# A change to a kernel

A Trainium2 kernel in raw Bass. Each change is traced through the code before it is run; then its result is given, and at the end why.

## The inputs

From the reference program:

~~~python
kernel_name = 'mk_cond_resid_d4_seqx_r4_d2e8c6'
~~~

The reference program's inputs, by name, type and shape:

~~~text
x: float32 [64, 64, 1024]
itok_B_0_15: int32 [64]
itok_B_0_2: int32 [64]
itok_B_0_7: int32 [64]
L0_cond_weights: float32 [16, 64, 64]
L1_cond_W: float32 [1024, 1024]
L1_cond_lora_A: float32 [5, 1024, 32]
L1_cond_lora_B_w: float32 [1024, 32]
L2_cond_weight: float32 [16, 1024, 1024]
L3_cond_W: float32 [1024, 1024]
L3_cond_Wr: float32 [8, 1024]
L3_cond_A: float32 [8, 16, 1024]
L3_cond_B: float32 [8, 1024, 16]
~~~

## The kernel

This version passes the check below. Parts that the changes do not touch are left out, as marked.

~~~python
from contextlib import ExitStack
import concourse.bass as bass
from concourse import mybir
ALU = mybir.AluOpType
ACT = mybir.ActivationFunctionType
F32 = mybir.dt.float32
F32R = mybir.dt.float32r
F16 = mybir.dt.float16
BF16 = mybir.dt.bfloat16
I32 = mybir.dt.int32
U32 = mybir.dt.uint32
X = mybir.AxisListType.X
ABSMAX = bass.bass_isa.ReduceOp.absmax
P = 128
EXPONENT = 0x7F800000
HI, LO = 0, 1
PASSES = [(HI, HI), (HI, LO), (LO, HI)]
TOP = 14
MEAN = 10
XTOP = TOP - MEAN
SCALE_MAX = 2.0 ** 60
WCHUNK = 2048
def cond_stack_kernel(nc, x, ids, W0, W1, A1, B1, W2, W3, A3, B3, shape_consts, out):
    B, C, D = x.shape
    NT = B * C // P
    K = D // P
    R1 = B1.shape[0]
    NL = A1.shape[2] // R1
    N1 = A1.shape[2]
    NE = A3.shape[2] - P
    N3 = A3.shape[2]
    RE = P // NE
    NA = W2.shape[0]
    WN = K * D
    BANK = 512
    HALVES = D // BANK
    assert 2 * C == P and NT * 2 == B and B >= 4 * NA
    with ExitStack() as ctx:
        def sb(name, shape, dt):
            return ctx.enter_context(nc.sbuf_tensor(name, shape, dt))
        def ps(name, shape, dt):
            return ctx.enter_context(nc.psum_tensor(name, shape, dt))
        def sem(name):
            return ctx.enter_context(nc.semaphore(name))
        w1 = sb("w1", [P, 2, WN], F16)
        w3 = sb("w3", [P, 2, WN], F16)
        w2 = sb("w2", [P, 2 * 2 * WN], F16)
# ... lines 48 to 55 stand in the diff
        parts = sb("parts", [P, 2, D], F16)
        xT = [sb(f"x{n}T", [P, 2, K, P], F16) for n in (1, 2, 3)]
        identh = sb("identh", [P, P], F16)
        consts = sb("consts", [P, P + B + 1], F32)
        ident, iotar, iotac = consts[:, 0:P], consts[0:B, P:P + B], consts[0:B, P + B:P + B + 1]
        iotae = consts[:, P:P + NE]
        ones = sb("ones", [1, P], F32)
        rowmax = sb("rowmax", [P, 3], F32)
        expo = sb("expo", [P, 3], F32)
        flip = sb("flip", [P, 3], F32)
# ... lines 66 to 82 stand in the diff
        c1 = sb("c1", [P, 1], F32)
        c3 = sb("c3", [P, 1], F32)
# ... lines 85 to 92 stand in the diff
        topf = sb("topf", [P, 8], F32)
        nmax = sb("nmax", [P, 1], F32)
# ... lines 95 to 102 stand in the diff
            at, scratch_end[0] = scratch_end[0], scratch_end[0] + cols
            assert scratch_end[0] <= D
            return scratch[0:rows, at:at + cols].bitcast(dt)
# ... lines 106 to 111 left out
        before = in_parts(B, B)
# ... lines 113 to 137 left out
        a1raw = over_w3_f32[:, 0:K * N1]
        a3raw = over_w3_f32[:, WCHUNK:WCHUNK + K * N3]
        w1raw = w2[:, 2 * WN:4 * WN].bitcast(F32)
        b1raw = xT[1][0:3 * R1].rearrange("p a k n -> p (a k n)").bitcast(F32)
        b3raw = xT[2][:, :, :, :].rearrange("p a k n -> p (a k n)").bitcast(F32)
        psY = ps("psY", [P, D], F32)
        psZ = ps("psZ", [P, D], F32)
# ... lines 145 to 151 stand in the diff
        same_ready, counted, order_ready, ordered = (
            sem(n) for n in ("same_ready", "counted", "order_ready", "ordered"))
        batch_ready, onecol_ready = sem("batch_ready"), sem("onecol_ready")
        b1_loaded, b3_loaded = sem("b1_loaded"), sem("b3_loaded")
        a_loaded = [sem("a1_loaded"), sem("a3_loaded")]
# ... lines 157 to 166 left out
        wmax_ready = sem("wmax_ready")
        wall_ready = sem("wall_ready")
        wrow_done, wrowmax_ready, wcast_done = sem("wrow_done"), sem("wrowmax_ready"), sem("wcast_done")
        wscale_ready = sem("wscale_ready")
        tmax_ready, trow_done, trowmax_ready, tcast_done = (
            sem(n) for n in ("tmax_ready", "trow_done", "trowmax_ready", "tcast_done"))
# ... lines 173 to 179 stand in the diff
        wprep_chain = sem("wprep_chain")
        tile_whi = sem("tile_whi")
        tile_wlo = sem("tile_wlo")
# ... lines 183 to 186 left out
        scale_ready = [sem(f"scale{n}_ready") for n in (1, 2, 3)]
        lo_ready = [sem(f"lo{n}_ready") for n in (1, 2, 3)]
        hi_ready = [sem(f"hi{n}_ready") for n in (1, 2, 3)]
        xT_done = [sem(f"x{n}T_done") for n in (1, 2, 3)]
        xT_ready = [sem(f"x{n}T_ready") for n in (1, 2, 3)]
        low_masked, low_ready, lowT_copied = sem("low_masked"), sem("low_ready"), sem("lowT_copied")
        top_ready, exp_ready, hg_ready, hgT_copied = (
            sem(n) for n in ("top_ready", "exp_ready", "hg_ready", "hgT_copied"))
        out_ready = sem("out_ready")
        bound_ready = [sem(f"bound{n}_ready") for n in (1, 2, 3)]
        scale_chain = [sem(f"scale{n}_chain") for n in (1, 2, 3)]
# ... lines 198 to 203 left out
        NCHUNK = WN // WCHUNK
        AT_A1, AT_W1, AT_E, AT_A3, AT_W3 = range(5)
        BY_TENSOR = 5
        UNITS = NCHUNK
# ... lines 208 to 222 left out
        def xT_of(n, u):
            return xT[0] if n == 2 and is_last(u) else xT[n]
        def on_tensor(n, u):
            return isinstance(u, int) and (u == 0 or n == 0 and u == 1 or n == 2 and is_last(u))
        def unscale_of(n, u):
            column = 3 if n == 2 and is_last(u) else n
            return unscale[:, column:column + 1]
# ... lines 230 to 236 stand in the diff
            def load_x(u, batch_of):
                if not (isinstance(u, int) and u == 0):
                    sp.wait_ge(x_ready[0], u)
                for h in range(2):
                    b = batch_of(h)
                    rows = slice(h * C, h * C + C)
                    sp.dma_start(xin[rows, :], x[bass.ds(b, 1)].rearrange("b c d -> (b c) d")
                                 ).then_inc(x_loaded, 16)
            def load_w0(u, adapter_of):
                for h in range(2):
                    rows = slice(h * C, h * C + C)
# ... lines 248 to 252 left out
            def transpose_parts(n, u):
                sp.wait_ge(hi_ready[n], u + 1)
                sp.wait_ge(lo_ready[n], u + 1)
                sp.sem_inc(transpose_due, 1)
# ... lines 257 to 264 left out
            def load_w3():
                for c in range(NCHUNK):
                    cols = slice(c * WCHUNK, c * WCHUNK + WCHUNK)
                    sp.wait_ge(whi_ready, c + 1)
                    sp.wait_ge(wlo_ready, c + 1)
                    sp.dma_start(w1raw[:, cols], W3[:, cols]).then_inc(w1_loaded[c], 16)
            def store(u):
                sp.wait_ge(out_ready, u + 1)
                for h in range(2):
                    b = sp.value_load(batch[0:1, bass.ds(2 * u + h, 1)], min_val=0, max_val=B - 1)
                    sp.dma_start(out[bass.ds(b, 1)].rearrange("b c d -> (b c) d"), x3_of(u)[h * C:h * C + C, :]
                                 ).then_inc(stored, 16)
            for n in range(3):
# ... lines 278 to 284 stand in the diff
            load_w1(0)
            load_w1(1)
            sp.wait_ge(batch_ready, 2)
# ... lines 288 to 301 stand in the diff
            store(0)
            with sp.Fori(2, NT - 1) as t:
                tile_loads(t + 1)
# ... lines 305 to 311 left out
            store(NT - 1)
            sp.wait_ge(stored, 32 * NT)
        @block.gpsimd
# ... lines 315 to 324 stand in the diff
                second, prior, _ = new_adapter(pool, t, 1)
                with pool.If(second > 0):
                    over_partitions(at_adapter(prior))
        @block.scalar
        def _(act):
            def high_parts(chunks, src, dst, n, scale_ap, done):
                for c in chunks:
                    at, m = c * WCHUNK, min(n, c * WCHUNK + WCHUNK)
                    nc.scalar.activation(dst(at, m), src[:, at:m], ACT.Copy, scale=scale_ap).then_inc(done, 1)
            def bound_chunk(c, src, n, loaded, over, column, adds=1):
                at, m = c * WCHUNK, min(n, c * WCHUNK + WCHUNK)
                act.wait_ge(*loaded)
                nc.scalar.activation(over[:, 0:m - at], src[:, at:m], ACT.Abs, accum_out=partmax[:, column:column + 1]
                                     ).then_inc(partmax_ready, adds)
            def bound_adapter(prior, over, chunks):
                i = at_adapter(prior)
                for c in chunks:
                    if c == 0:
                        act.wait_ge(wscale_ready, i)
                    else:
                        act.wait_ge(partmax_ready, i * UNITS + c)
                    bound_chunk(c, raw, WN, raw_chunks(prior)[c], over, c)
                act.drain()
# ... lines 348 to 350 left out
            def high_adapter(prior, slot, chunks):
                act.wait_ge(wscale_ready, at_adapter(prior) + 1)
                high_chunks(slot, chunks)
            def high_first_adapter(chunks):
                act.wait_ge(wscale_ready, AT_E + 1)
# ... lines 356 to 362 left out
            def row_bound(n, u):
                act.wait_ge(x_ready[n], u + 1)
                over = xT_of(n, u)[:, HI].rearrange("p k n -> p (k n)").bitcast(BF16)
                nc.scalar.activation(over, (x1, x2, x3_of(u))[n], ACT.Abs, scale=2.0 ** -MEAN,
                                     accum_out=rowmax[:, n:n + 1]).then_inc(bound_ready[n], 1)
# ... lines 368 to 374 left out
            def copy_transposed(n, u):
                act.wait_ge(xT_done[n], 2 if is_last(u) else u + 1)
                nc.scalar.copy(xT_of(n, u)[:, HI], psT[:, HI])
                nc.scalar.copy(xT_of(n, u)[:, LO], psT[:, LO]).then_inc(xT_ready[n], 16)
            def copy_high_transposed(n, u):
                act.wait_ge(xT_done[n], u + 1)
                nc.scalar.copy(xT[n][:, HI], psT[:, HI]).then_inc(xT_ready[n], 8)
            def load_adapter(prior, a):
                for c in range(NCHUNK):
                    cols = slice(c * WCHUNK, c * WCHUNK + WCHUNK)
                    act.wait_ge(whi_ready, split_before(prior) - NCHUNK + c + 1)
                    act.wait_ge(wlo_ready, split_before(prior) - NCHUNK + c + 1)
                    act.dma_start(raw[:, cols], W2[bass.ds(a, 1)].rearrange("a p n -> (a p) n")[:, cols]
                                  ).then_inc(raw_loaded[c], 16)
            def adapter_id(u, which):
# ... lines 390 to 399 stand in the diff
            def second_adapter(u):
# ... lines 401 to 407 stand in the diff
                act.wait_ge(wscale_ready, AT_W1 + 1)
                high_parts(chunks, w1raw, lambda c, m: w1[:, HI, c:m], WN, wscale[:, W1_:W1_ + 1], whi_ready)
            def high_w3(chunks):
                act.wait_ge(wscale_ready, AT_W3 + 1)
                high_parts(chunks, w1raw, lambda c, m: w3[:, HI, c:m], WN, wscale[:, W3_:W3_ + 1], fixed_hi)
            def high_small(i, raw_i, dst, n, column):
                act.wait_ge(wscale_ready, i + 1)
# ... lines 415 to 422 stand in the diff
            bound_w1(2)
            bound_w1(3)
            high_part(0, 0)
# ... lines 426 to 431 stand in the diff
            high_part(1, 0)
            high_first_adapter([0])
            copy_high_transposed(1, 0)
            high_first_adapter([1, 2])
# ... lines 436 to 448 stand in the diff
            high_w3([1])
            copy_transposed(2, 0)
            high_w3([2])
            copy_lowT(1)
            high_w3([3])
            act.wait_ge(fixed_lo, SMALL_CHUNKS + NCHUNK)
# ... lines 455 to 498 left out
        def _(dve):
            def scale_from(maxima, e, f, chain, base):
                nc.vector.tensor_scalar(f.bitcast(I32), maxima.bitcast(I32), EXPONENT, EXPONENT,
                                        ALU.bitwise_and, ALU.bitwise_xor).then_inc(chain, 1)
                nc.vector.tensor_scalar(e.bitcast(I32), maxima.bitcast(I32), EXPONENT, None,
                                        ALU.bitwise_and).then_inc(chain, 1)
                dve.wait_ge(chain, base + 2)
            WLINKS = 4
# ... lines 507 to 534 stand in the diff
                    weight_scale_of(at_adapter(prior), psU[:, CAST_AT:CAST_AT + 1], slot + SLOT)
                    adapter_low(prior, slot, [0])
            def second_scale(prior, slot):
                weight_max(at_adapter(prior), 0)
                dve.wait_ge(wall_ready, prior)
                weight_scale_of(at_adapter(prior), wall[:, 0:1], slot + SLOT)
            def low_parts(i, src, hi, lo, n, scale_ap, hi_done, hi_base, lo_done, chunks):
                dve.wait_ge(wprep_chain, i * WLINKS + WLINKS)
                dve.wait_ge(wscale_ready, i + 1)
                for j in chunks:
                    c, m = j * WCHUNK, min(n, j * WCHUNK + WCHUNK)
                    dve.wait_ge(hi_done, hi_base + j + 1)
                    nc.vector.scalar_tensor_tensor(out=lo(c, m), in0=src[:, c:m], scalar=scale_ap, in1=hi(c, m),
                                                   op0=ALU.mult, op1=ALU.subtract).then_inc(lo_done, 1)
# ... lines 549 to 560 left out
            ROWLINKS, UNSCALELINKS = 2, 2
# ... lines 562 to 570 left out
            def row_scale(n, u):
                base = u * ROWLINKS
# ... lines 573 to 575 left out
                nc.vector.tensor_scalar(scale[:, n:n + 1], f, 2.0 ** (XTOP - 1), SCALE_MAX,
                                        ALU.mult, ALU.min).then_inc(scale_ready[n], 1)
# ... lines 578 to 580 left out
            def row_unscale(n, u):
                base = u * UNSCALELINKS
                if n == 1:
                    nc.vector.tensor_tensor(w2inv[:, 0:1], winvtop[:, SLOT:SLOT + 1], notslot[:, bass.ds(u, 1)],
                                            ALU.mult).then_inc(unscale_chain, 1)
                    dve.wait_ge(unscale_chain, base + 1)
                    nc.vector.scalar_tensor_tensor(out=w2inv[:, 1:2], in0=winvtop[:, SLOT + 1:SLOT + 2],
                                                   scalar=tok[:, 2, bass.ds(u, 1)], in1=w2inv[:, 0:1],
                                                   op0=ALU.mult, op1=ALU.add).then_inc(unscale_chain, 1)
                    dve.wait_ge(unscale_chain, base + 2)
                by = (winvtop[:, W1_:W1_ + 1], w2inv[:, 1:2], winvtop[:, W3_:W3_ + 1])[n]
                nc.vector.tensor_scalar(unscale_of(n, u), expo[:, n:n + 1], 2.0 ** XTOP / SCALE_MAX, by,
                                        ALU.max, ALU.mult).then_inc(unscale_ready[n], 1)
            def split_low(n, u):
                src = rows_of(n, u)
                if n != 1 and not (isinstance(u, int) and u == 0):
                    row_unscale(n, u)
                if n == 2:
                    nc.vector.tensor_scalar(inv3[:, :], expo[:, n:n + 1], 2.0 ** XTOP / SCALE_MAX,
                                            winvtop[:, A3_:A3_ + 1], ALU.max, ALU.mult).then_inc(inv3_ready, 1)
# ... lines 601 to 611 left out
            def add_x2(u):
                dve.wait_ge(l1_done, u + 1)
                dve.wait_ge(unscale_ready[0], u + 1)
                nc.vector.scalar_tensor_tensor(out=x2, in0=psY[:, :], scalar=unscale[:, 0:1], in1=x1,
                                               op0=ALU.mult, op1=ALU.add).then_inc(x_ready[1], 1)
# ... lines 617 to 619 left out
            def add_x3(u, first):
# ... lines 621 to 624 left out
                nc.vector.scalar_tensor_tensor(out=x3_of(u), in0=psZ[:, :], scalar=unscale[:, 1:2], in1=x2,
                                               op0=ALU.mult, op1=ALU.add).then_inc(x_ready[2], 1)
            def make_out(u):
                dve.wait_ge(l3_done, u + 1)
                dve.wait_ge(unscale_ready[2], u + 1)
                nc.vector.scalar_tensor_tensor(out=x3_of(u), in0=psY[:, :], scalar=unscale_of(2, u), in1=x3_of(u),
                                               op0=ALU.mult, op1=ALU.add).then_inc(out_ready, 1)
            def make_low(u):
                dve.wait_ge(la1_done, u + 1)
                nc.vector.scalar_tensor_tensor(
                    out=lowm[:, :, :], in0=psS[:, 0:N1].rearrange("p (l r) -> p r l", l=NL), scalar=c1[:, 0:1],
                    in1=lmask[:, bass.ds(u, 1), :].to_broadcast([P, R1, NL]),
                    op0=ALU.mult, op1=ALU.mult).then_inc(low_masked, 1)
                dve.wait_ge(low_masked, u + 1)
                nc.vector.tensor_reduce(low[:, :], lowm[:, :, :], X, ALU.add).then_inc(low_chain, 1)
                dve.wait_ge(low_chain, u * 2 + 1)
# ... lines 641 to 647 stand in the diff
                choose_experts(u)
                weigh_experts(u)
                gate_rows(u)
            def choose_experts(u):
                base = u * GLINKS
                nc.vector.tensor_scalar(lbias[:, :], iotae, tok[:, 1, bass.ds(u, 1)], 5.0, ALU.is_equal, ALU.mult
                                        ).then_inc(gate_chain, 1)
                dve.wait_ge(gate_chain, base + 1)
                dve.wait_ge(la3_done, u + 1)
                dve.wait_ge(inv3_ready, u + 1)
                nc.vector.scalar_tensor_tensor(out=logits[:, :], in0=psS[:, P:N3], scalar=inv3[:, 0:1],
                                               in1=lbias[:, :],
                                               op0=ALU.mult, op1=ALU.add).then_inc(gate_chain, 1)
                dve.drain()
                nc.vector.max(top8[:, :], logits[:, :]).then_inc(gate_chain, 1)
                dve.wait_ge(gate_chain, base + 3)
                nc.vector.tensor_scalar(nmax[:, :], top8[:, 0:1], -1.0, None, ALU.mult).then_inc(top_ready, 1)
                nc.vector.max_index(topi[:, :], top8[:, :], logits[:, :]).then_inc(gate_chain, 1)
                dve.wait_ge(gate_chain, base + 4)
                nc.vector.tensor_copy(topf[:, :], topi[:, :]).then_inc(gate_chain, 1)
            def weigh_experts(u):
                base = u * GLINKS
                dve.wait_ge(exp_ready, u + 1)
                nc.vector.tensor_scalar(g[:, 1:2], g[:, 0:1], 1.0, None, ALU.add).then_inc(gate_chain, 1)
                dve.wait_ge(gate_chain, base + 6)
                nc.vector.reciprocal(g[:, 2:3], g[:, 1:2]).then_inc(gate_chain, 1)
                dve.wait_ge(gate_chain, base + 7)
# ... lines 675 to 678 left out
                dve.wait_ge(gate_chain, base + 9)
                nc.vector.tensor_scalar(gates[:, 1, :], iotae, topf[:, 1:2], g[:, 3:4], ALU.is_equal, ALU.mult
                                        ).then_inc(gate_chain, 1)
                dve.wait_ge(gate_chain, base + 10)
                nc.vector.scalar_tensor_tensor(out=gates[:, 0, :], in0=gates[:, 0, :], scalar=c3[:, 0:1],
                                               in1=gates[:, 1, :], op0=ALU.mult, op1=ALU.add
                                               ).then_inc(gate_chain, 1)
            def gate_rows(u):
                dve.wait_ge(gate_chain, u * GLINKS + GLINKS)
                nc.vector.tensor_tensor(hg[:, :].rearrange("p (e r) -> p e r", e=NE),
                                        psS[:, 0:P].rearrange("p (e r) -> p e r", e=NE),
                                        gates[:, 0, :].unsqueeze(2).to_broadcast([P, NE, RE]),
                                        ALU.mult).then_inc(hg_chain, 1)
# ... lines 692 to 698 stand in the diff
                choose_experts(t - 1)
                row_scale(1, t)
# ... lines 701 to 720 left out
            def link(ins):
                ins.then_inc(route_chain, 1)
                links[0] += 1
                dve.wait_ge(route_chain, links[0])
# ... lines 725 to 755 left out
            nc.vector.tensor_scalar(diag[:, :], ident[0:B, 0:B], keycol[:, 0:1], None, ALU.mult).then_inc(order_ready, 1)
# ... lines 757 to 791 left out
            link(nc.vector.tensor_copy(tok[:, :, :], psU[:, 0:3 * NT].rearrange("p (n t) -> p n t", n=3)))
            nc.vector.tensor_scalar(notslot[:, :], tok[:, 2, :], -1.0, 1.0, ALU.mult, ALU.add)
            for n in range(NL):
                nc.vector.tensor_scalar(lmask[:, :, n], tok[:, 0, :], float(n), 0.5, ALU.is_equal, ALU.mult)
            link(nc.vector.memset(lbias[:, :], 0.0))
            def fixed_low(i, src, n, dst, col, hi_done, before, lo_done):
                low_parts(i, src, lambda c, m: dst[:, HI, c:m], lambda c, m: dst[:, LO, c:m], n,
                          wscale[:, col:col + 1], hi_done, before, lo_done, range(-(-n // WCHUNK)))
# ... lines 800 to 834 stand in the diff
            split_adapter(AT_E, 0, 0, [0, 1])
            split_scale(0, 1)
            split_adapter(AT_E, 0, 0, [2])
            split_low(0, 1)
# ... lines 839 to 849 stand in the diff
            split_low(2, 0)
            dve.wait_ge(wprep_chain, AT_W3 * WLINKS + WLINKS)
            row_unscale(2, 0)
            low_w3([1])
            make_low(1)
# ... lines 855 to 860 stand in the diff
            last = NT - 1
            x2_and_gates(last)
            row_unscale(1, last)
            add_x3(last, False)
            row_scale(2, last)
            split_low(2, last)
            make_out(last - 1)
# ... lines 868 to 870 left out
        def _(pe):
            def layer0(u, tiles_before):
# ... lines 873 to 878 left out
                for n in range(HALVES):
                    cols = slice(n * BANK, n * BANK + BANK)
                    last = nc.tensor.matmul(psZ[:, cols], w0[:, :], xin[:, cols], start=True, stop=True)
                last.then_inc(l0_done, 1)
            def copied_before(n, u):
                if not isinstance(u, int):
# ... lines 885 to 895 stand in the diff
                pe.wait_ge(lo_ready[n], u + 1)
                if (n, u) != (0, 0):
                    pe.wait_ge(*copied_before(n, u))
                for part in (HI, LO):
                    for k in range(K):
                        last = nc.tensor.transpose(psT[:, part, k, :], parts[:, part, k * P:k * P + P], identh[:, :])
                last.then_inc(xT_done[n], 1)
            def projection(xt, w, n, done):
                for k in range(K):
                    for i, (xp, wp) in enumerate(PASSES):
                        last = nc.tensor.matmul(psS[:, 0:n], xt[:, xp, k, :], w[:, wp, k * n:k * n + n],
                                                start=(k == 0 and i == 0), stop=(k == K - 1 and i == 2))
                last.then_inc(done, 1)
# ... lines 909 to 917 left out
            FIRST, SECOND = range(K // 2), range(K // 2, K)
            def low_rank(n, terms, done):
                for i, (lhsT, b) in enumerate(terms):
                    last = nc.tensor.matmul(psY[:, n * BANK:n * BANK + BANK], lhsT, b[:, n * BANK:n * BANK + BANK],
                                            start=False, stop=(i == len(terms) - 1))
                if n == HALVES - 1:
# ... lines 924 to 930 stand in the diff
                low_rank(n, [(lowT[:, :], b1)], l1_done)
            def layer1(t, tiles_before):
# ... lines 933 to 935 left out
                projection(xT[0], a1, N1, la1_done)
# ... lines 937 to 947 left out
                pe.wait_ge(hgT_copied, t - 1)
# ... lines 949 to 953 left out
            def projection3(v, x2_next=True):
# ... lines 955 to 957 left out
                projection(xT_of(2, v), a3, N3, la3_done)
            def gated_transposes(v, x2_next=True):
                pe.wait_ge(hg_ready, v + 1)
# ... lines 961 to 967 stand in the diff
                low_rank(n, [(hgT[:, xp, :], b3[:, wp, :]) for xp, wp in PASSES], l3_done)
            def layer3(v, first):
# ... lines 970 to 983 left out
                if first:
                    pe.wait_ge(b3_ready, 1)
                for n in range(HALVES):
                    low_rank3(v, n)
            def weights2(slot, part, k, n):
                at = (slot * 2 + part) * WN + k * D + n * BANK
                return w2[:, at:at + BANK]
            def next_row(t):
                pe.wait_ge(tmax_ready, t)
# ... lines 993 to 999 stand in the diff
                    with pe.If(variant == v):
                        for k in range(K):
                            if n == 1 and k == 2 and adapter_next:
                                next_cast(t)
                            for i, (xp, wp) in enumerate(PASSES):
                                start, stop = k == 0 and i == 0, k == K - 1 and i == 2
                                cols = slice(n * BANK, n * BANK + BANK)
                                if v < 2:
                                    last = nc.tensor.matmul(psZ[:, cols], xT[1][:, xp, k, :], weights2(v, wp, k, n),
                                                            start=start, stop=stop)
                                else:
                                    for h, slot in enumerate((v - 2, 3 - v)):
                                        rows = slice(h * C, h * C + C)
                                        last = nc.tensor.matmul(psZ[rows, cols], xT[1][:, xp, k, rows],
                                                                weights2(slot, wp, k, n), start=start, stop=stop)
                        if n == HALVES - 1:
                            last.then_inc(l2_done, 1)
            def layer2_first():
                pe.wait_ge(xT_ready[1], 16)
                pe.wait_ge(x_ready[0], 2)
                for c in range(NCHUNK):
                    pe.wait_ge(whi_ready, NCHUNK + c + 1)
                    pe.wait_ge(wlo_ready, NCHUNK + c + 1)
                    for n in range(HALVES):
                        for k in blocks_of(c):
                            for i, (xp, wp) in enumerate(PASSES):
                                last = nc.tensor.matmul(psZ[:, n * BANK:n * BANK + BANK], xT[1][:, xp, k, :],
                                                        weights2(0, wp, k, n),
                                                        start=(k == 0 and i == 0), stop=(k == K - 1 and i == 2))
                last.then_inc(l2_done, 1)
# ... lines 1030 to 1046 left out
            for n in range(4):
                last = nc.tensor.matmul(psS[0:1, (n + 2) * B:(n + 3) * B], vals[:, n:n + 1], perm1h[:, :],
                                        start=True, stop=True)
            last.then_inc(sorted_done, 1)
            pe.wait_ge(ctl_ready, 1)
            for n, row in enumerate((srt[:, 2, :], srt[:, 3, :], parity[:, :])):
                for h in range(2):
# ... lines 1054 to 1060 stand in the diff
            pe.wait_ge(fixed_hi, 1)
            pe.wait_ge(fixed_lo, 1)
            pe.wait_ge(xT_ready[0], 16)
            projection(xT[0], a1, N1, la1_done)
            for c in range(NCHUNK):
                pe.wait_ge(whi_ready, c + 1)
                pe.wait_ge(wlo_ready, c + 1)
                for n in range(HALVES):
                    product(xT[0], w1, n, blocks_of(c))
            low_transpose(0)
            pe.wait_ge(b1_ready, 1)
            for n in range(HALVES):
                low_rank1(0, n)
            layer0(1, 1)
# ... lines 1075 to 1081 stand in the diff
            layer1(1, 1)
            layer3(0, True)
            layer2(1, variant, True)
# ... lines 1085 to 1154 left out
~~~

## The check

Each version is built for the chip and then run in the instruction-level simulator with its race detector on. The run must end, and the outputs must be finite and agree with the reference within bounds. A version can fail by a data race, a semaphore race, a deadlock, NaN or inf, wrong values, a read of memory that it has not written, or a refusal by the build. The simulator fills memory that was never written with NaN and refuses most reads of bytes that still belong to an earlier tile. The race detector takes semaphore waits and drains, with what follows from them, as order. Queue order serves between TensorE's matmuls and transposes, except in the row-tile case below; on another engine it does not order a compute instruction's write after an earlier compute instruction's read, whatever the distance. It also counts as data races, when nothing orders them, two engines on one PSUM bank and 32-partition quadrant, reads included; two matmuls from different row tiles of one tiling mode into one bank and quadrant; and two Pool instructions in which different Q7 cores both read or both write the same 16 partitions, the cores being counted from each operand's start partition. A wait on an engine's compute instruction covers its earlier compute instructions. Most reads of SBUF or PSUM bytes last written under another tensor's name are refused, padding included.

## Change 1, to the kernel above

~~~diff
--- before.py
+++ after.py
@@ -48,8 +48,8 @@
         raw = sb("raw", [P, WN], F32)
         a1 = sb("a1", [P, 2, K * N1], F16)
         a3 = sb("a3", [P, 2, K * N3], F16)
-        b1 = sb("b1", [3 * R1, D], F32R)
-        b3 = sb("b3", [P, 2, D], F32R)
+        b1 = sb("b1", [3 * R1, D], F16)
+        b3 = sb("b3", [P, 2, D], F16)
         w0 = sb("w0", [P, P], F32)
         xs = sb("xs", [P, 4, D], F32)
         xin, x1, x2, x3 = (xs[:, i, :] for i in range(4))
@@ -66,17 +66,17 @@
         scale = sb("scale", [P, 3], F32)
         unscale = sb("unscale", [P, 4], F32)
         inv3 = sb("inv3", [P, 1], F32)
-        NW = 6
-        W1_, A1_, W3_, A3_, SLOT = 0, 1, 2, 3, 4
-        FROM_A1, FROM_A3, FROM_W1 = 4, 5, 6
-        partmax = sb("partmax", [P, 10], F32)
-        wmax = sb("wmax", [P, 2], F32)
+        NW = 8
+        W1_, A1_, B1_, W3_, A3_, B3_, SLOT = range(7)
+        FROM_A1, FROM_B1, FROM_A3, FROM_B3, FROM_W1 = 4, 5, 6, 7, 8
+        partmax = sb("partmax", [P, 12], F32)
+        wmax = sb("wmax", [P, 3], F32)
         wall = sb("wall", [P, 1], F32)
-        wrow = sb("wrow", [1, 1], F32)
+        wrow = sb("wrow", [1, 2], F32)
         onecol = sb("onecol", [P, 1], F32)
-        waited = sb("waited", [P, 1], F32)
-        wexpo = sb("wexpo", [P, 1], F32)
-        wflip = sb("wflip", [P, 1], F32)
+        wexpo = sb("wexpo", [P, 2], F32)
+        wflip = sb("wflip", [P, 2], F32)
+        least = [sb(f"least{n}", [P, 4], F32) for n in (1, 3)]
         wscale = sb("wscale", [P, NW], F32)
         winv = sb("winv", [P, NW], F32)
         winvtop = sb("winvtop", [P, NW], F32)
@@ -85,8 +85,8 @@
         w2inv = sb("w2inv", [P, 3], F32)
         lowm = sb("lowm", [P, R1, NL], F32)
         low = sb("low", [P, R1], F32)
-        lowp = sb("lowp", [P, 3, R1], F32R)
-        lowT = sb("lowT", [3 * R1, P], F32R)
+        lowp = sb("lowp", [P, 3, R1], F16)
+        lowT = sb("lowT", [3 * R1, P], F16)
         logits = sb("logits", [P, NE], F32)
         top8 = sb("top8", [P, 8], F32)
         topi = sb("topi", [P, 8], U32)
@@ -95,8 +95,8 @@
         g = sb("g", [P, 4], F32)
         gates = sb("gates", [P, 2, NE], F32)
         hg = sb("hg", [P, P], F32)
-        hgp = sb("hgp", [P, 2, P], F32R)
-        hgT = sb("hgT", [P, 2, P], F32R)
+        hgp = sb("hgp", [P, 2, P], F16)
+        hgT = sb("hgT", [P, 2, P], F16)
         scratch = parts[:, :, :].rearrange("p a n -> p (a n)").bitcast(F32)
         scratch_end = [0]
         def in_parts(rows, cols, dt=F32):
@@ -145,7 +145,8 @@
         psT = ps("psT", [P, 2, K, P], F16)
         psS = ps("psS", [P, BANK], F32)
         psU = ps("psU", [P, BANK], F32)
-        over_x1T, over_x3T = (xT[n][:, :, :, :].rearrange("p a k n -> p (a k n)").bitcast(BF16) for n in (0, 2))
+        psUh = psU[:, :].bitcast(F16)
+        over_x1T, over_x2T, over_x3T = (xT[n][:, :, :, :].rearrange("p a k n -> p (a k n)").bitcast(BF16) for n in range(3))
         def over_w3(place):
             return w3[:, :, :].rearrange("p a n -> p (a n)")[:, place * WCHUNK:place * WCHUNK + WCHUNK].bitcast(BF16)
         ids_loaded = sem("ids_loaded")
@@ -173,7 +174,7 @@
         transpose_due = sem("transpose_due")
         partmax_ready = sem("partmax_ready")
         fixed_hi, fixed_lo = sem("fixed_hi"), sem("fixed_lo")
-        b_chain = sem("b_chain")
+        bhi_ready = sem("bhi_ready")
         b1_ready, b3_ready = sem("b1_ready"), sem("b3_ready")
         whi_ready = sem("whi_ready")
         wlo_ready = sem("wlo_ready")
@@ -230,7 +231,7 @@
         def raw_chunks(before):
             return [(semaphore, before * 16 + 16) for semaphore in raw_loaded]
         SMALL_CHUNKS = 2
-        ROW_AT, CAST_AT = 2 * P, 3 * P
+        ROW_AT, CAST_AT = P, 3 * P
         block = ctx.enter_context(nc.Block())
         @block.sync
         def _(sp):
@@ -278,7 +279,10 @@
                 sp.dma_start(idcol[:, n:n + 1], ids[n].rearrange("(b o) -> b o", o=1)).then_inc(ids_loaded, 16)
             sp.dma_start(idrow[:, :], ids[0].partition_broadcast(B)).then_inc(ids_loaded, 16)
             sp.dma_start(consts[:, :], shape_consts).then_inc(ids_loaded, 16)
+            def load_b1(i):
+                sp.dma_start(b1raw[i * R1:i * R1 + R1, :], B1).then_inc(b1_loaded, 16)
             sp.dma_start(a1raw, A1.rearrange("p k n -> p (k n)")).then_inc(a_loaded[0], 16)
+            load_b1(0)
             def load_w1(c):
                 cols = slice(c * WCHUNK, c * WCHUNK + WCHUNK)
                 sp.dma_start(w1raw[:, cols], W1[:, cols]).then_inc(w1_loaded[c], 16)
@@ -288,14 +292,14 @@
             tile_loads(0)
             load_w1(2)
             load_w1(3)
-            for i in range(3):
-                sp.dma_start(b1raw[i * R1:i * R1 + R1, :], B1).then_inc(b1_loaded, 16)
+            load_b1(1)
+            load_b1(2)
             sp.wait_ge(ctl_ready, 1)
             load_first_adapter()
             tile_loads(1)
             sp.dma_start(a3raw, A3.rearrange("p k n -> p (k n)")).then_inc(a_loaded[1], 16)
+            sp.dma_start(b3raw, B3).then_inc(b3_loaded, 16)
             load_w3()
-            sp.dma_start(b3raw, B3).then_inc(b3_loaded, 16)
             tile_loads(2)
             transpose_parts(1, 1)
             transpose_parts(0, 2)
@@ -315,10 +319,11 @@
         def _(pool):
             def over_partitions(c):
                 pool.wait_ge(wmax_ready, c + 1)
-                nc.gpsimd.tensor_tensor(wmax[:, 1:2], wmax[:, 0:1], onecol[:, :], ALU.mult)
+                nc.gpsimd.tensor_tensor(wmax[:, 2:3], wmax[:, 0:1], onecol[:, :], ALU.mult)
                 pool.drain()
-                nc.gpsimd.partition_all_reduce(wall[:, 0:1], wmax[:, 1:2], P, ABSMAX).then_inc(wall_ready, 1)
-            nc.gpsimd.memset(onecol[:, :], 1.0).then_inc(onecol_ready, 1)
+                nc.gpsimd.partition_all_reduce(wall[:, 0:1], wmax[:, 2:3], P, ABSMAX).then_inc(wall_ready, 1)
+            nc.gpsimd.memset(onecol[:, :], 1.0)
+            nc.gpsimd.memset(partmax[:, :], 0.0).then_inc(onecol_ready, 1)
             pool.drain()
             pool.wait_ge(ctl_ready, 1)
             with pool.Fori(2, NT) as t:
@@ -390,10 +395,10 @@
                 return act.value_load(ctl[0:1, (AD_1, AD_2)[which], bass.ds(u, 1)], min_val=0, max_val=NA - 1)
             def copy_lowT(u):
                 act.wait_ge(lowT_done, u + 1)
-                nc.scalar.copy(lowT[:, :], psU[0:3 * R1, 0:P]).then_inc(lowT_copied, 1)
+                nc.scalar.copy(lowT[:, :], psUh[0:3 * R1, 0:P]).then_inc(lowT_copied, 1)
             def copy_hgT(u):
                 act.wait_ge(hgT_done, u + 1)
-                nc.scalar.copy(hgT[:, :, :], psU[:, 0:2 * P].rearrange("p (a n) -> p a n", a=2)).then_inc(hgT_copied, 1)
+                nc.scalar.copy(hgT[:, :, :], psUh[:, 0:2 * P].rearrange("p (a n) -> p a n", a=2)).then_inc(hgT_copied, 1)
             def gate_exp(u):
                 act.wait_ge(top_ready, u + 1)
                 nc.scalar.activation(g[:, 0:1], top8[:, 1:2], ACT.Exp, bias=nmax[:, 0:1]).then_inc(exp_ready, 1)
@@ -401,7 +406,7 @@
                 with act.If(has_second(act, u) > 0):
                     n, prior, slot = new_adapter(act, u, 1)
                     load_adapter(prior, adapter_id(u, 1))
-                    bound_adapter(prior, over_x3T, range(NCHUNK))
+                    bound_adapter(prior, over_x2T, range(NCHUNK))
                     high_adapter(prior, slot, range(NCHUNK))
                 act.drain().then_inc(tile_whi, 1)
             def high_w1(chunks):
@@ -415,8 +420,16 @@
                 high_parts([0], raw_i, lambda c, m: dst[:, HI, c:m], n, wscale[:, column:column + 1], fixed_hi)
             def bound_w1(c):
                 bound_chunk(c, w1raw, WN, (w1_loaded[c], 16), over_w3(4 + c), FROM_W1 + c)
+            def bound_b(rows, src, loaded, over, column):
+                act.wait_ge(*loaded)
+                nc.scalar.activation(over[0:rows, 0:D], src[0:rows, :], ACT.Abs, accum_out=partmax[0:rows, column:column + 1]
+                                     ).then_inc(partmax_ready, 1)
+            def high_b(src, dst, rows, loaded, column):
+                act.wait_ge(*loaded)
+                nc.scalar.activation(dst, src, ACT.Copy, scale=wscale[0:rows, column:column + 1]).then_inc(bhi_ready, 1)
             act.wait_ge(onecol_ready, 1)
-            bound_chunk(0, a1raw, K * N1, (a_loaded[0], 16), over_w3(7), FROM_A1, UNITS)
+            bound_chunk(0, a1raw, K * N1, (a_loaded[0], 16), over_w3(7), FROM_A1, UNITS - 1)
+            bound_b(R1, b1raw, (b1_loaded, 16), over_w3(6), FROM_B1)
             bound_w1(0)
             high_small(AT_A1, a1raw, a1, K * N1, A1_)
             bound_w1(1)
@@ -426,6 +439,7 @@
             high_w1([0])
             copy_high_transposed(0, 0)
             high_w1([1, 2, 3])
+            high_b(b1raw, b1[:, :], 3 * R1, (b1_loaded, 16 * 3), B1_)
             for c in range(NCHUNK):
                 bound_chunk(c, raw, WN, raw_chunks(0)[c], over_w3(4 + c), c)
             copy_lowT(0)
@@ -436,13 +450,15 @@
             high_part(0, 1)
             high_first_adapter([3])
             act.drain().then_inc(tile_whi, 2)
-            bound_chunk(0, a3raw, K * N3, (a_loaded[1], 16), over_w3(4), FROM_A3, UNITS)
+            bound_chunk(0, a3raw, K * N3, (a_loaded[1], 16), over_w3(4), FROM_A3, UNITS - 1)
+            bound_b(P, b3raw, (b3_loaded, 16), over_w3(7), FROM_B3)
             act.wait_ge(wscale_ready, AT_A3)
             act.wait_ge(partmax_ready, AT_W3 * UNITS)
             for c in range(NCHUNK):
                 bound_chunk(c, w1raw, WN, (w1_loaded[c], 32), over_w3(4 + c), FROM_W1 + c)
             copy_high_transposed(0, 1)
             high_small(AT_A3, a3raw, a3, K * N3, A3_)
+            high_b(b3raw, b3[:, HI, :], P, (b3_loaded, 16), B3_)
             act.wait_ge(fixed_lo, 2)
             high_w3([0])
             high_part(2, 0)
@@ -507,28 +523,67 @@
             def weight_max(i, column, pieces=NCHUNK):
                 dve.wait_ge(partmax_ready, i * UNITS + UNITS)
                 nc.vector.tensor_reduce(wmax[:, 0:1], partmax[:, column:column + pieces], X, ALU.max).then_inc(wmax_ready, 1)
-            def weight_scale_of(i, maxima, col):
+            def weight_scale_of(i, maxima, col, n=1):
                 base = i * WLINKS
-                scale_from(maxima, wexpo[:, :], wflip[:, :], wprep_chain, base)
-                at = bass.ds(col, 1)
-                nc.vector.tensor_scalar(winv[:, at], wexpo[:, :], 2.0 ** TOP / SCALE_MAX, 2.0 ** -TOP,
+                scale_from(maxima, wexpo[:, 0:n], wflip[:, 0:n], wprep_chain, base)
+                at = bass.ds(col, n)
+                nc.vector.tensor_scalar(winv[:, at], wexpo[:, 0:n], 2.0 ** TOP / SCALE_MAX, 2.0 ** -TOP,
                                         ALU.max, ALU.mult).then_inc(wprep_chain, 1)
-                nc.vector.tensor_scalar(winvtop[:, at], wexpo[:, :], 2.0 ** TOP / SCALE_MAX, 2.0 ** (-TOP - XTOP),
+                nc.vector.tensor_scalar(winvtop[:, at], wexpo[:, 0:n], 2.0 ** TOP / SCALE_MAX, 2.0 ** (-TOP - XTOP),
                                         ALU.max, ALU.mult).then_inc(wprep_chain, 1)
-                nc.vector.tensor_scalar(wscale[:, at], wflip[:, :], 2.0 ** (TOP - 1), SCALE_MAX,
+                nc.vector.tensor_scalar(wscale[:, at], wflip[:, 0:n], 2.0 ** (TOP - 1), SCALE_MAX,
                                         ALU.mult, ALU.min).then_inc(wscale_ready, 1)
-            def weight_scale_by_tensor(i, col, column=0, pieces=NCHUNK):
-                weight_max(i, column, pieces)
+            LEAST, MOST, MOST_TOP = 1, 2, 3
+            def scale_with_low_rank(i, maxima, col, least):
+                base = i * WLINKS
+                scale_from(maxima, wexpo[:, 0:1], wflip[:, 0:1], wprep_chain, base)
+                nc.vector.scalar_tensor_tensor(out=winv[:, col:col + 1], in0=wexpo[:, 0:1], scalar=2.0 ** -TOP,
+                                               in1=least[:, MOST:MOST + 1], op0=ALU.mult, op1=ALU.max
+                                               ).then_inc(wprep_chain, 1)
+                nc.vector.scalar_tensor_tensor(out=winvtop[:, col:col + 1], in0=wexpo[:, 0:1],
+                                               scalar=2.0 ** (-TOP - XTOP), in1=least[:, MOST_TOP:MOST_TOP + 1],
+                                               op0=ALU.mult, op1=ALU.max).then_inc(wprep_chain, 1)
+                nc.vector.scalar_tensor_tensor(out=wscale[:, col:col + 1], in0=wflip[:, 0:1], scalar=2.0 ** (TOP - 1),
+                                               in1=least[:, LEAST:LEAST + 1], op0=ALU.mult, op1=ALU.min
+                                               ).then_inc(wscale_ready, 1)
+            def low_rank_limit(a, least, room):
+                b = a + 1
+                dve.wait_ge(wprep_chain, (AT_A1 if a == A1_ else AT_A3) * WLINKS + WLINKS)
+                dve.wait_ge(wscale_ready, (AT_A1 if a == A1_ else AT_A3) + 1)
+                nc.vector.tensor_scalar(least[:, 0:1], wscale[:, a:a + 1], wscale[:, b:b + 1], 2.0 ** -room,
+                                        ALU.mult, ALU.mult)
+                link(nc.vector.tensor_scalar(least[:, MOST:MOST + 1], winv[:, a:a + 1], winv[:, b:b + 1], 2.0 ** room,
+                                             ALU.mult, ALU.mult))
+                nc.vector.tensor_scalar(least[:, LEAST:LEAST + 1], least[:, 0:1], SCALE_MAX, None, ALU.min)
+                nc.vector.tensor_scalar(least[:, MOST_TOP:MOST_TOP + 1], least[:, MOST:MOST + 1], 1.0 / SCALE_MAX,
+                                        2.0 ** -XTOP, ALU.max, ALU.mult)
+                link(nc.vector.tensor_scalar(least[:, MOST:MOST + 1], least[:, MOST:MOST + 1], 1.0 / SCALE_MAX, None,
+                                             ALU.max))
+            def row_max(i):
                 dve.wait_ge(wrow_done, i + 1)
-                nc.vector.tensor_reduce(wrow[:, :], psU[0:1, ROW_AT:ROW_AT + P], X, ALU.max).then_inc(wrowmax_ready, 1)
+                nc.vector.tensor_reduce(wrow[:, 0:1], psU[0:1, ROW_AT:ROW_AT + P], X, ALU.max).then_inc(wrowmax_ready, 1)
                 dve.wait_ge(wcast_done, i + 1)
-                weight_scale_of(i, psU[:, CAST_AT:CAST_AT + 1], col)
+            def weight_scale_by_tensor(i, col, column, least=None):
+                weight_max(i, column)
+                row_max(i)
+                if least is None:
+                    weight_scale_of(i, psU[:, CAST_AT:CAST_AT + 1], col)
+                else:
+                    scale_with_low_rank(i, psU[:, CAST_AT:CAST_AT + 1], col, least)
+            def low_rank_scales(i, col, column):
+                dve.wait_ge(partmax_ready, i * UNITS + UNITS)
+                nc.vector.tensor_copy(wmax[:, 0:2], partmax[:, column:column + 2]).then_inc(wmax_ready, 1)
+                dve.wait_ge(wrow_done, i + 1)
+                nc.vector.tensor_reduce(wrow[:, :], psU[0:1, ROW_AT:ROW_AT + 2 * P].rearrange("p (a n) -> p a n", a=2),
+                                        X, ALU.max).then_inc(wrowmax_ready, 1)
+                dve.wait_ge(wcast_done, i + 1)
+                weight_scale_of(i, psU[:, CAST_AT:CAST_AT + 2], col, 2)
             def next_scale(t, n, prior, slot):
                 with dve.If(n > 0):
                     weight_max(at_adapter(prior), 0)
                 dve.drain().then_inc(tmax_ready, 1)
                 dve.wait_ge(trow_done, t)
-                nc.vector.tensor_reduce(wrow[:, :], psU[0:1, ROW_AT:ROW_AT + P], X, ALU.max).then_inc(trowmax_ready, 1)
+                nc.vector.tensor_reduce(wrow[:, 0:1], psU[0:1, ROW_AT:ROW_AT + P], X, ALU.max).then_inc(trowmax_ready, 1)
                 with dve.If(n > 0):
                     dve.wait_ge(tcast_done, t)
                     dve.sem_inc(wall_ready, 1)
@@ -641,7 +696,7 @@
                 nc.vector.tensor_copy(lowp[:, 2, :], low[:, :])
                 nc.vector.tensor_copy(lowp[:, 0, :], low[:, :]).then_inc(low_chain, 1)
                 dve.wait_ge(low_chain, u * 2 + 2)
-                nc.vector.tensor_tensor(lowp[:, 1, :], low[:, :], lowp[:, 0, :].bitcast(F32), ALU.subtract
+                nc.vector.tensor_tensor(lowp[:, 1, :], low[:, :], lowp[:, 0, :], ALU.subtract
                                         ).then_inc(low_ready, 1)
             GLINKS = 11
             def make_gates(u):
@@ -692,7 +747,7 @@
                 dve.wait_ge(hg_chain, u * 2 + 1)
                 nc.vector.tensor_copy(hgp[:, HI, :], hg[:, :]).then_inc(hg_chain, 1)
                 dve.wait_ge(hg_chain, u * 2 + 2)
-                nc.vector.tensor_tensor(hgp[:, LO, :], hg[:, :], hgp[:, HI, :].bitcast(F32), ALU.subtract
+                nc.vector.tensor_tensor(hgp[:, LO, :], hg[:, :], hgp[:, HI, :], ALU.subtract
                                         ).then_inc(hg_ready, 1)
             def x2_and_gates(t):
                 add_x2(t)
@@ -800,35 +855,35 @@
             def low_w3(chunks):
                 low_parts(AT_W3, w1raw, lambda c, m: w3[:, HI, c:m], lambda c, m: w3[:, LO, c:m], WN,
                           wscale[:, W3_:W3_ + 1], fixed_hi, SMALL_CHUNKS, fixed_lo, chunks)
+            def low_b(src, hi, lo, rows, column, number, done):
+                dve.wait_ge(bhi_ready, number)
+                nc.vector.scalar_tensor_tensor(out=lo, in0=src, scalar=wscale[rows, column:column + 1], in1=hi,
+                                               op0=ALU.mult, op1=ALU.subtract).then_inc(done, 1)
             def prepare_b1():
-                dve.wait_ge(b1_loaded, 16 * 3)
-                link(nc.vector.tensor_copy(b1[:, :], b1raw))
-                low_rows = slice(2 * R1, 3 * R1)
-                nc.vector.tensor_tensor(b1[low_rows, :], b1raw[low_rows, :], b1[low_rows, :].bitcast(F32),
-                                        ALU.subtract).then_inc(b1_ready, 1)
+                rows = slice(2 * R1, 3 * R1)
+                low_b(b1raw[rows, :], b1[rows, :], b1[rows, :], rows, B1_, 1, b1_ready)
             def prepare_b3():
-                dve.wait_ge(b3_loaded, 16)
-                link(nc.vector.tensor_copy(b3[:, HI, :], b3raw))
-                nc.vector.tensor_tensor(b3[:, LO, :], b3raw, b3[:, HI, :].bitcast(F32),
-                                        ALU.subtract).then_inc(b3_ready, 1)
+                low_b(b3raw, b3[:, HI, :], b3[:, LO, :], slice(0, P), B3_, 2, b3_ready)
             def copy_low_transposed(n, u):
                 dve.wait_ge(xT_done[n], u + 1)
                 nc.vector.tensor_copy(xT[n][:, LO], psT[:, LO]).then_inc(xT_ready[n], 8)
-            weight_scale_by_tensor(AT_A1, A1_, FROM_A1, 1)
+            low_rank_scales(AT_A1, A1_, FROM_A1)
+            low_rank_limit(A1_, least[0], 12)
             fixed_low(AT_A1, a1raw, K * N1, a1, A1_, fixed_hi, 0, fixed_lo)
             add_x1(0)
             split_scale(0, 0)
-            weight_scale_by_tensor(AT_W1, W1_, FROM_W1)
+            weight_scale_by_tensor(AT_W1, W1_, FROM_W1, least[0])
             split_low(0, 0)
             copy_low_transposed(0, 0)
             fixed_low(AT_W1, w1raw, WN, w1, W1_, whi_ready, 0, wlo_ready)
             row_unscale(0, 0)
-            link(nc.vector.tensor_tensor(c1[:, :], wscale[:, W1_:W1_ + 1], winv[:, A1_:A1_ + 1], ALU.mult))
+            link(nc.vector.tensor_scalar(c1[:, :], wscale[:, W1_:W1_ + 1], winv[:, A1_:A1_ + 1], winv[:, B1_:B1_ + 1],
+                                         ALU.mult, ALU.mult))
             make_low(0)
             prepare_b1()
             add_x2(0)
             split_scale(1, 0)
-            weight_scale_by_tensor(AT_E, SLOT)
+            weight_scale_by_tensor(AT_E, SLOT, 0)
             split_low(1, 0)
             add_x1(1)
             copy_low_transposed(1, 0)
@@ -839,11 +894,12 @@
             split_adapter(AT_E, 0, 0, [3])
             dve.drain().then_inc(tile_wlo, 2)
             row_unscale(1, 0)
-            prepare_b3()
-            weight_scale_by_tensor(AT_A3, A3_, FROM_A3, 1)
-            weight_scale_by_tensor(AT_W3, W3_, FROM_W1)
+            low_rank_scales(AT_A3, A3_, FROM_A3)
+            low_rank_limit(A3_, least[1], 14)
+            weight_scale_by_tensor(AT_W3, W3_, FROM_W1, least[1])
             copy_low_transposed(0, 1)
             fixed_low(AT_A3, a3raw, K * N3, a3, A3_, fixed_hi, 1, fixed_lo)
+            prepare_b3()
             add_x3(0, True)
             split_scale(2, 0)
             low_w3([0])
@@ -855,6 +911,7 @@
             low_w3([2, 3])
             link(nc.vector.tensor_scalar(c3[:, :], wscale[:, W3_:W3_ + 1], winv[:, A3_:A3_ + 1], 2.0,
                                          ALU.mult, ALU.mult))
+            link(nc.vector.tensor_scalar(c3[:, :], c3[:, :], winv[:, B3_:B3_ + 1], None, ALU.mult))
             tile_step(1)
             with dve.Fori(2, NT - 1) as t:
                 tile_step(t)
@@ -885,11 +942,13 @@
                     return xT_ready[2], u * 16
                 return {(1, 0): (xT_ready[0], 16), (0, 1): (xT_ready[1], 16), (2, 0): (xT_ready[0], 32)}.get(
                     (n, u), (xT_ready[2], u * 16))
-            def over_partitions(i):
+            def over_partitions(i, columns=1):
                 pe.wait_ge(wmax_ready, i + 1)
-                nc.tensor.transpose(psU[0:1, ROW_AT:ROW_AT + P], wmax[:, 0:1], ident).then_inc(wrow_done, 1)
+                for n in range(columns):
+                    last = nc.tensor.transpose(psU[0:1, ROW_AT + n * P:ROW_AT + n * P + P], wmax[:, n:n + 1], ident)
+                last.then_inc(wrow_done, 1)
                 pe.wait_ge(wrowmax_ready, i + 1)
-                nc.tensor.matmul(psU[:, CAST_AT:CAST_AT + 1], ones[:, :], wrow[:, :], start=True, stop=True
+                nc.tensor.matmul(psU[:, CAST_AT:CAST_AT + columns], ones[:, :], wrow[:, 0:columns], start=True, stop=True
                                  ).then_inc(wcast_done, 1)
             def transposes(n, u):
                 pe.wait_ge(hi_ready[n], u + 1)
@@ -924,7 +983,7 @@
                     last.then_inc(done, 1)
             def low_transpose(t):
                 pe.wait_ge(low_ready, t + 1)
-                nc.tensor.transpose(psU[0:3 * R1, 0:P], lowp[:, :, :].rearrange("p a r -> p (a r)").bitcast(F32), ident
+                nc.tensor.transpose(psUh[0:3 * R1, 0:P], lowp[:, :, :].rearrange("p a r -> p (a r)"), identh[:, :]
                                     ).then_inc(lowT_done, 1)
             def low_rank1(t, n):
                 pe.wait_ge(lowT_copied, t + 1)
@@ -961,7 +1020,7 @@
                 if x2_next:
                     pe.wait_ge(lowT_copied, v + 2)
                 for part in (HI, LO):
-                    last = nc.tensor.transpose(psU[:, part * P:part * P + P], hgp[:, part, :].bitcast(F32), ident)
+                    last = nc.tensor.transpose(psUh[:, part * P:part * P + P], hgp[:, part, :], identh[:, :])
                 last.then_inc(hgT_done, 1)
             def low_rank3(v, n):
                 pe.wait_ge(hgT_copied, v + 1)
@@ -993,7 +1052,7 @@
                 nc.tensor.transpose(psU[0:1, ROW_AT:ROW_AT + P], wmax[:, 0:1], ident).then_inc(trow_done, 1)
             def next_cast(t):
                 pe.wait_ge(trowmax_ready, t)
-                nc.tensor.matmul(psU[:, CAST_AT:CAST_AT + 1], ones[:, :], wrow[:, :], start=True, stop=True
+                nc.tensor.matmul(psU[:, CAST_AT:CAST_AT + 1], ones[:, :], wrow[:, 0:1], start=True, stop=True
                                  ).then_inc(tcast_done, 1)
             def layer2_half(t, variant, n, adapter_next):
                 for v in range(4):
@@ -1054,7 +1113,7 @@
                     last = nc.tensor.matmul(psU[h * C:h * C + C, n * NT:n * NT + NT], ones[:, 0:C],
                                             row.rearrange("p (t h) -> p h t", h=2)[:, h, :], start=True, stop=True)
             last.then_inc(tok_done, 1)
-            over_partitions(AT_A1)
+            over_partitions(AT_A1, 2)
             layer0(0, 0)
             over_partitions(AT_W1)
             transposes(0, 0)
@@ -1075,7 +1134,7 @@
             over_partitions(AT_E)
             transposes(1, 0)
             layer2_first()
-            over_partitions(AT_A3)
+            over_partitions(AT_A3, 2)
             over_partitions(AT_W3)
             transposes(0, 1)
             variant = variant_of(1)
~~~

### Trace

1. Hunks in order.
- b1, b3: F32R to F16.
- NW 6 to 8 with new B1_ and B3_ columns; partmax 12, wmax 3, wrow 2, wexpo/wflip 2 columns; `waited` gone; new `least` tensors of [P,4].
- lowp, lowT, hgp, hgT: F16.
- psUh, an F16 view of psU, and over_x2T. b_chain becomes bhi_ready. ROW_AT goes from 2P to P.
- SP: B1 loads split, with the first one early; the B3 load moves ahead of load_w3.
- Pool: wmax column 2 is the product; a memset of partmax is added.
- ACT: copies from psUh; second_adapter uses over_x2T; bound_b and high_b are new; A1 and A3 add UNITS-1.
- DVE: scales for two columns, scale_with_low_rank, low_rank_limit, row_max, low_rank_scales, new prepare_b1 and prepare_b3, c1 and c3 extended.
- PE: over_partitions with columns, F16 transposes through psUh, wrow[:, 0:1].

2. Columns. `W1_, A1_, B1_, W3_, A3_, B3_, SLOT = range(7)` puts A1/B1 at 1,2, A3/B3 at 4,5 and the slots at 6,7, so NW = 8 holds them. The partmax columns are adapter 0-3, A1 4, B1 5, A3 6, B3 7 and W1/W3 8-11, which is 12. `weight_scale_of(..., col, 2)` writes adjacent columns. The indices agree.

3. Does partmax_ready still count four per tensor? With UNITS = NCHUNK (chunks 0..3, so 4), A1 adds 3 and bound_b adds 1, giving 4. W1 gives 8, the adapter 12, A3 plus B3 16, W3 20. `act.wait_ge(partmax_ready, AT_W3 * UNITS)` asks for 16, the total with A3 plus B3. `low_rank_scales` for A3 waits for 3*4+4 = 16, so both columns are written. The counts hold.

4. bound_b for B1 writes only rows 0:R1 of partmax column 5, while DVE copies all 128 rows. The other rows come from `nc.gpsimd.memset(partmax[:, :], 0.0).then_inc(onecol_ready, 1)`. ACT waits on onecol_ready before its first accumulation, and DVE waits on ACT's partmax_ready. Zeros are therefore in place and ordered. The onecol memset precedes it on the same queue, and the pool drain follows.

5. psU layout in fp32 columns: psUh 0:2P covers 0:128, rows at 128:384, cast at 384:386. Nothing overlaps, and the total is inside 512. PE's over_partitions(AT_A1, 2) waits wmax_ready, which DVE raises after copying tok out of psU. DVE reads the rows after wrow_done and PE casts after wrowmax_ready, so the one-bank handoff alternates. The F16 transposes have F16 input, F16 identity and F16 output, with 128 or 3*R1 partitions and even runs of 128 starting at aligned words, which the Trainium skill's PSUM page allows.

6. wmax is rewritten by DVE for tensor i+1 after PE read it for i. DVE has waited wrow_done and wcast_done by then. wexpo and wflip are rewritten in the next scale_from. The intervening wmax_ready, awaited by PE, covers the earlier DVE instructions, and DVE waits wrow_done, which follows. That reuse is ordered.

7. WLINKS = 4: scale_with_low_rank increments wprep_chain twice in scale_from, then once for winv and once for winvtop, making 4. wscale_ready gets one. The values match too: winv is expo*2^-14 or MOST, and wscale is flip*2^13 or LEAST, where MOST and LEAST are reciprocal powers of two within the clamps.

8. low_rank_limit, instruction by instruction on DVE.
 a. `nc.vector.tensor_scalar(least[:, 0:1], ...)` with no increment.
 b. `link(... least[:, MOST:MOST + 1] ...)`; its wait covers a and b.
 c. LEAST from least[:, 0:1], with no increment.
 d. `nc.vector.tensor_scalar(least[:, MOST_TOP:MOST_TOP + 1], least[:, MOST:MOST + 1], ...)` reads column 2, with no increment and no wait.
 e. `link(nc.vector.tensor_scalar(least[:, MOST:MOST + 1], least[:, MOST:MOST + 1], 1.0 / SCALE_MAX, None, ALU.max))` writes column 2.
Is d's read ordered before e's write? link raises route_chain on e itself and waits after it. Between d and e there is no wait, drain or semaphore. The check says that, off TensorE, queue order does not order a write after an earlier read, whatever the distance. So d and e form an unordered write-after-read on least column 2. It first occurs at `low_rank_limit(A1_, least[0], 12)`, which is straight-line code reached on every run.

9. Could another engine's handoff between d and e cover it? The two are adjacent in the text, and no argument evaluation issues a wait. Nothing closes the question. The value would likely be right, since e streams behind d, but the race remains.

10. Remaining places. In c3, the second link rewrites c3 in place after the first link's wait, so it is ordered. high_b has no wscale wait, but for B1 it follows `act.wait_ge(wscale_ready, AT_W1 + 1)` in high_w1, and for B3 it follows high_small's wait for AT_A3 + 1. prepare_b1 waits bhi_ready 1, after the whole of b1 is written. Its operands start at partition 2*R1, as they did before.

11. b3raw lies in xT[2]. ACT's high_b reads it before bhi_ready 2, and prepare_b3 reads it before add_x3(0). copy_transposed(2, 0) overwrites xT[2] only after xT_done[2], which PE raises after its wait for lo_ready[2], raised behind prepare_b3 on DVE. This is ordered. No cycle shows: the B3 load depends only on SP reaching it, and it now stands before load_w3's waits.

12. over_x2T makes second_adapter overwrite all of xT[1], which layer2 reads and prepared parts later fill. The call sites and their waits are in omitted lines, so this stays undecided.

13. Weighing: counts, columns, PSUM layout and operand types hold. The fault met first, and present on every schedule, is the adjacent read and overwrite of least[:, MOST] on the Vector engine with no wait between. The forecast is that the race detector reports a data race there.

Verdict before the run: it fails with a data race (chance of passing: 14 in 100).

### Result

The version failed with a semaphore race.

~~~text
SemaphoreRace: SP (I-120) increments semaphore 107:b1_loaded from 16 to 32 and is not ordered after Activation (I-597)'s wait for it >= 16, which can be met by SP (I-58) (incremented it to 16) and also by this update: on hardware the wait may pass after either.
~~~

## Trying a fix

Three DMAs raise b1_loaded by 16 each. Change 1 issues load_b1(0) early and lets bound_b wait for 16, while load_b1(1) and load_b1(2) follow on SP with no wait for the first transfer. The message names SP I-120 raising 16 to 32, and I-58 reaching 16. DMA completions are unordered, so a later copy may supply the 16 while rows 0:R1 are missing. The count of 48 in high_b takes all three and is sound. The later increments must follow the first one: an SP wait for 16 before load_b1(1) supplies that for both, without another semaphore. Separately, step 8's unordered read and overwrite of least[:, MOST] on the Vector engine stands in printed code, so the read is linked too.

~~~diff
--- before.py
+++ after.py
@@ -293,4 +293,5 @@
             load_w1(2)
             load_w1(3)
+            sp.wait_ge(b1_loaded, 16)
             load_b1(1)
             load_b1(2)
@@ -556,6 +557,6 @@
                                              ALU.mult, ALU.mult))
                 nc.vector.tensor_scalar(least[:, LEAST:LEAST + 1], least[:, 0:1], SCALE_MAX, None, ALU.min)
-                nc.vector.tensor_scalar(least[:, MOST_TOP:MOST_TOP + 1], least[:, MOST:MOST + 1], 1.0 / SCALE_MAX,
-                                        2.0 ** -XTOP, ALU.max, ALU.mult)
+                link(nc.vector.tensor_scalar(least[:, MOST_TOP:MOST_TOP + 1], least[:, MOST:MOST + 1], 1.0 / SCALE_MAX,
+                                             2.0 ** -XTOP, ALU.max, ALU.mult))
                 link(nc.vector.tensor_scalar(least[:, MOST:MOST + 1], least[:, MOST:MOST + 1], 1.0 / SCALE_MAX, None,
                                              ALU.max))
~~~

The SP wait can be met only by load_b1(0), so both later increments follow the one that bound_b counts. That load waits for nothing on another engine, so no cycle arises. The added link counts itself through links[0] and orders the MOST_TOP read before MOST is rewritten. The main remaining risk is a hidden fault around over_x2T, whose call sites are left out. A pass is likelier than not. Chance of passing: 72 in 100.

The patched version passed the check.

The run confirms that the two hunks together pass the check; the patched version was not run on a chip. The SP wait cures the fault: both later increments now follow the counted one. It gives up any overlap of the first B1 load with the other two, and holds SP's later issues behind it as well. The added `link` was not tested alone, so neither a race on `least` nor its need is proven.

## Why change 1 failed

By the check's rule, an increment that a wait did not count is safe when it is ordered after the wait, or after the increments that the wait counted. Before the change the only printed wait was for the final total, `dve.wait_ge(b1_loaded, 16 * 3)`, with no later increment. The Trainium skill's DMA page gives the chip hazard: early engine completions of a second DMA can fill the count before the first has landed.

The trace in hindsight. No step visited `b1_loaded`. Step 1 noted "B1 loads split, with the first one early", and steps 3 and 4 checked the count and the zeroed rows behind `bound_b`, but not its own wait. Step 10 checked `high_b` for its scale and passed over its wait for the loads. No step asked whether a later increment could also meet an earlier wait on the same semaphore. The printed order of the SP loads, with no wait on `b1_loaded` before the second, was enough to raise that question, and the message settles it.

Steps 8 and 9 forecast a data race on `least[:, MOST:MOST + 1]`, and step 13 made it the verdict. Step 13's "The fault met first" was false: the failing run named only the semaphore race. The patched version puts a wait between that read and write. The runs therefore neither confirm nor refute the forecast pair, and the pass settles nothing about it on the chip.

To carry over. When a change splits a group of DMAs and adds a wait for an intermediate total, list every later increment of that semaphore and find what orders each one after the wait, or after the increments that the wait counts; otherwise the early load needs a wait behind it or its own semaphore.
